# A change to a kernel

A Trainium2 kernel in raw Bass. Each change is traced through the code before it is run; then its result is given, and at the end why.

## The inputs

The reference program's inputs, by name, type and shape:

~~~text
x: float32 [16, 112, 256]
ctx_1024: float32 [16, 375, 256]
mask_1x1xSxS2_if1: int32 [1, 1, 112, 375]
mask_BxS2_bf1: bool [16, 375]
L0_attn_Wqkv: float32 [256, 768]
L0_attn_bqkv: float32 [768]
L0_attn_Wproj: float32 [256, 256]
L0_attn_bproj: float32 [256]
L0_attn_gamma: float32 []
L0_xattn_W_q: float32 [256, 256]
L0_xattn_W_k: float32 [256, 256]
L0_xattn_W_v: float32 [256, 256]
L0_xattn_W_o: float32 [256, 256]
L0_ffn_gate_w: float32 [256, 8]
L0_ffn_gate_b: float32 [8]
L0_ffn_w1: float32 [8, 256, 1024]
L0_ffn_b1: float32 [8, 1024]
L0_ffn_w2: float32 [8, 1024, 256]
L0_ffn_b2: float32 [8, 256]
L0_ffn_ws1: float32 [256, 1024]
L0_ffn_bs1: float32 [1024]
L0_ffn_ws2: float32 [1024, 256]
L0_ffn_bs2: float32 [256]
L1_attn_Wq: float32 [256, 256]
L1_attn_bq: float32 [256]
L1_attn_Wk: float32 [256, 256]
L1_attn_bk: float32 [256]
L1_attn_Wv: float32 [256, 256]
L1_attn_bv: float32 [256]
L1_attn_Wo: float32 [256, 256]
L1_attn_bo: float32 [256]
L1_attn_J_attn: float32 [16, 16, 16]
L1_attn_lambda_attn: float32 []
L1_xattn_W_q: float32 [256, 256]
L1_xattn_b_q: float32 [256]
L1_xattn_W_kv: float32 [256, 512]
L1_xattn_b_kv: float32 [512]
L1_xattn_W_o: float32 [256, 256]
L1_xattn_b_o: float32 [256]
L1_ffn_q_w: float32 [1024, 256]
L1_ffn_k_w: float32 [1024, 256]
L1_ffn_v_w: float32 [64, 256, 128]
L1_ffn_o_w: float32 [64, 128, 256]
L1_ffn_sel_v_w: float32 [64, 256]
L1_ffn_sel_o_w: float32 [64, 256]
L1_ffn_route_scale: float32 [1]
~~~

## The kernel

This version passes the check below. Parts that the changes do not touch are left out, as marked.

~~~python
from contextlib import ExitStack
import concourse.bass as bass
from concourse import mybir
F32 = mybir.dt.float32
F32R = mybir.dt.float32r
U8 = mybir.dt.uint8
I32 = mybir.dt.int32
BF16 = mybir.dt.bfloat16
ALU = mybir.AluOpType
ACT = mybir.ActivationFunctionType
AX = mybir.AxisListType
B, T, D = 16, 112, 256
TOK = B * T
P = 128
DC = D // P
# ... lines 16 to 19 left out
CT = CB * T
ST = 2 * P
H, HD = 16, 16
# ... lines 23 to 36 left out
    def sb(self, name, shape, dt=F32):
        return self.stack.enter_context(self.nc.sbuf_tensor(f"{self.name}_{name}", shape, dt))
# ... lines 39 to 42 left out
    def sem(self, name):
        self.sems.append(self.nc.alloc_semaphore(f"{self.name}_{name}"))
        return self.sems[-1]
# ... lines 46 to 48 left out
    def __init__(self, engine, sem, base=0):
        self.engine, self.sem, self.base, self.n = engine, sem, base, 0
    def link(self, instruction, passed=None):
        self.n += 1
        instruction.then_inc(self.sem, 1)
        if passed is None:
            self.engine.wait_ge(self.sem, self.base + self.n)
        else:
            wait_apart(self.engine, passed, (self.sem, self.base + self.n))
def wait(engine, sem, count):
    if not isinstance(count, int) or count > 0:
        engine.wait_ge(sem, count)
def wait_apart(engine, passed, *waits):
    for sem, count in waits:
        wait(engine, sem, count)
    if not all(isinstance(count, int) for sem, count in waits):
# ... lines 65 to 73 left out
def stage_load(nc, x_in, x, xt, ident, pairs, gate):
    with Stage(nc, "load") as s:
        ps = s.banks("ps", 4)
        loaded = [s.sem(f"loaded{c}") for c in range(NC)]
        pairs_loaded, ident_zero, ident_ready = s.sem("pairs_loaded"), s.sem("ident_zero"), s.sem("ident_ready")
        transposed, xt_ready = s.sem("transposed"), s.sem("xt_ready")
# ... lines 80 to 90 left out
        def _(pool):
            pool.memset(ident[:], 0.0).then_inc(ident_zero, 1)
            pool.wait_ge(ident_zero, 1)
            pool.affine_select(out=ident[:], in_=ident[:], compare_op=ALU.not_equal, fill=1.0, base=0,
                               pattern=[[-1, P]], channel_multiplier=1).then_inc(ident_ready, 1)
# ... lines 96 to 115 left out
def stage_decay_attention(nc, x, xt, ident, w, wp, qk_bias, v_bias, y_bias, gam, ahead):
    with Stage(nc, "decay") as s:
# ... lines 118 to 121 left out
        qk = s.sb("qk", [P, 4, CT])
# ... lines 123 to 137 left out
        ps = s.banks("ps", 8)
# ... lines 139 to 141 left out
        xs_ready, qk_done, v_done, qk_ready = (s.sem(n) for n in ("xs_ready", "qk_done", "v_done", "qk_ready"))
        chain = s.sem("chain")
        s_done, shifted, exped, normed = s.sem("s_done"), s.sem("shifted"), s.sem("exped"), s.sem("normed")
        t_done, pt_ready, o_done, o_ready = (s.sem(n) for n in ("t_done", "pt_ready", "o_done", "o_ready"))
        y_done, var_ready, rstd_ready, xn_ready = (s.sem(n) for n in ("y_done", "var_ready", "rstd_ready", "xn_ready"))
        xt_done, xt_ready, x_stored = s.sem("xt_done"), s.sem("xt_ready"), s.sem("x_stored")
# ... lines 148 to 159 left out
        def _(pool):
# ... lines 161 to 166 left out
            pool.affine_select(out=mask[:], in_=mask[:], compare_op=ALU.is_ge, fill=0.0, base=0,
                               pattern=[[-1, T]], channel_multiplier=1).then_inc(mask_ready, 1)
# ... lines 169 to 174 left out
        def _(pe):
# ... lines 176 to 198 left out
            def step(c, first, last_chunk):
# ... lines 200 to 213 left out
                if not last_chunk:
                    pe.wait_ge(qk_ready, 4 * c + 8)
# ... lines 216 to 232 left out
        def _(act):
            def queries_keys(c):
                for m in range(4):
                    act.wait_ge(qk_done, 4 * c + m + 1)
                    if m == 0:
                        wait(act, s_done, c)
                    nc.scalar.activation(qk[:, m, :], ps[:, m, 0:CT], ACT.Identity,
                                         bias=qk_bias[:, m:m + 1]).then_inc(qk_ready, 1)
            def store_turned(c):
                for d in range(DC):
                    wait_apart(act, act_passed, (xt_done, DC * c + d + 1))
                    nc.scalar.copy(xt[:, d, ds(c * CT, CT)], ps[:, 4 + d, 0:CT]).then_inc(xt_ready, 1)
            def step(c, first, last_chunk):
# ... lines 246 to 251 left out
                nc.scalar.activation(e[:], sc[:], ACT.Exp, scale=1.0 / 16.0).then_inc(exped, 1)
# ... lines 253 to 264 left out
        def _(dve):
# ... lines 266 to 269 left out
            def step(c, first, last_chunk):
                ch = Chain(dve, chain, CB + c * CHAIN)
                dve.wait_ge(s_done, c + 1)
# ... lines 273 to 280 left out
                nc.vector.tensor_tensor(pr[:], e[:], ri[:].unsqueeze(2).broadcast_to([T, CB, T]),
                                        ALU.mult).then_inc(normed, 1)
# ... lines 283 to 298 left out
                if not first:
                    dve.wait_ge(xt_done, DC * c)
# ... lines 301 to 303 left out
                last.then_inc(xn_ready, 1)
# ... lines 305 to 310 left out
def stage_cross_attention(nc, name, x, xt, ident, ctx, wraw, w_loaded, cx_raw, ctx_loaded, transposed, constants,
                          const_loaded, mask, mask_by_batch, ahead):
    with Stage(nc, name) as s:
# ... lines 314 to 317 left out
        qk_bias, v_bias, o_bias = constants or (s.sb("qk_bias", [P, 2, DC]), s.sb("v_bias", [P, D]), s.sb("o_bias", [T, D]))
# ... lines 319 to 322 left out
        ks = s.sb("ks", [P, 2 * DC, S2], F32R)
        qs = s.sb("qs", [P, 2 * DC, T], F32R)
# ... lines 325 to 347 left out
        ps = s.banks("ps", 8)
        FRONT, SCORES, TURNED, OUT, TAIL = 0, 2, 4, 6, 7
        dve_passed, sp_passed, pool_passed = s.sem("dve_passed"), s.sem("sp_passed"), s.sem("pool_passed")
        w_turned, w_ready = s.sem("w_turned"), s.sem("w_ready")
        const_ready, mask_ready, v_zero = (s.sem(n) for n in ("const_ready", "mask_ready", "v_zero"))
# ... lines 353 to 355 left out
        q_stacked, k_stacked = s.sem("q_stacked"), s.sem("k_stacked")
        x_stored = s.sem("x_stored")
        s_done, s_max, exped, t_done = (s.sem(n) for n in ("s_done", "s_max", "exped", "t_done"))
# ... lines 359 to 361 left out
        xn_ready, xt_done, xt_ready, chain = (s.sem(n) for n in ("xn_ready", "xt_done", "xt_ready", "chain"))
# ... lines 363 to 410 left out
        def _(sp):
# ... lines 412 to 420 left out
            def store(b, parity):
# ... lines 422 to 426 left out
                wait_apart(sp, sp_passed, (k_stacked, (b - 1) * K_PARTS * 16))
                sp.dma_start(k_dram[parity][:].rearrange("(c p) s -> p c s", p=P), ks[:].bitcast(F32))\
                    .then_inc(k_stored, 16)
            def stack(b, parity):
                wait_apart(sp, sp_passed, (q_stored, (b + 1) * 16))
                wait_apart(sp, sp_passed, (s_done, (b - 1) * H))
                if isinstance(b, int) and b < 2:
                    sp.wait_ge(stack_zero, 1)
                for part, source in enumerate((0, 0, D)):
                    for i in range(2):
                        r = part * PAIR + i * HD
                        sp.dma_start(q[parity][r:r + HD, :, i, :].bitcast(F32),
                                     q_dram[parity][source:source + D, :]
                                     .rearrange("(j i d) t -> i d j t", i=2, d=HD)[i]).then_inc(q_stacked, 16)
                wait_apart(sp, sp_passed, (k_stored, (b + 1) * 16))
                for part, source in enumerate((0, D, 0)):
                    sp.dma_start(kk[parity][part * PAIR:(part + 1) * PAIR, :, 0:S2].bitcast(F32),
                                 k_dram[parity][source:source + D, :].rearrange("(j r) s -> r j s", r=PAIR))\
                        .then_inc(k_stacked, 16)
# ... lines 446 to 476 left out
        def _(pool):
# ... lines 478 to 488 left out
            pool.memset(half[:], -0.5).then_inc(const_ready, 1)
# ... lines 490 to 500 left out
            def normalise(b):
                pool.wait_ge(var_ready, b + 1)
                pool.tensor_tensor(rstd[:], var[:], half[:], ALU.pow).then_inc(rstd_ready, 1)
                pool.wait_ge(xn_ready, b + 1)
                pool.tensor_copy(x[:, ds(b, 1), :], xn[:].unsqueeze(1)).then_inc(x_stored, 1)
# ... lines 506 to 508 left out
        def _(pe):
# ... lines 510 to 518 left out
            def front(g, parity, u):
                bank = ps[:, FRONT + bank_of(u), :]
                wait_front_read(pe, g, u - 2)
                if u in (C0, C1):
                    c = u - C0
                    if u == C0:
                        pe.wait_ge(ctx_loaded[parity], (g + 1 - parity) * 8 + 16)
                    for t in range(KT):
                        last = nc.tensor.transpose(bank[:, t * KP:(t + 1) * KP],
                                                   cx_raw[parity][:, t, c * P:(c + 1) * P], ident[0:KP, 0:KP])
                elif u in (V0, V1, V2):
                    t = u - V0
                    for k in range(DC):
                        last = nc.tensor.matmul(bank[0:KP, 0:D], cx[:, k, t * KP:(t + 1) * KP], w[VW][:, k, :],
                                                start=k == 0, stop=k == DC - 1)
                elif u == Q:
                    for m in range(DC):
                        for k in range(DC):
                            last = nc.tensor.matmul(bank[:, m * T:(m + 1) * T],
                                                    w[QW][:, k, m * P:(m + 1) * P], xt[:, k, ds((g + 1) * T, T)],
                                                    start=k == 0, stop=k == DC - 1)
                else:
                    if u == K0:
                        pe.wait_ge(f_act, act_count(g, C1))
                    for k in range(DC):
                        last = nc.tensor.matmul(bank[:, 0:S2], w[KW][:, k, (u - K0) * P:(u - K0 + 1) * P], cx[:, k, :],
                                                start=k == 0, stop=k == DC - 1)
                last.then_inc(f_done, 1)
            def scores(b, parity, h):
                if h == 0:
                    wait_front_read(pe, b, V2)
                    pe.wait_ge(q_stacked, (b + 1) * Q_PARTS * 16)
                    pe.wait_ge(k_stacked, (b + 1) * K_PARTS * 16)
                wait(pe, s_max, b * H + h - 1)
                nc.tensor.matmul(ps[0:T, SCORES + h % 2, 0:KEYS], q[parity][:, h // 2, h % 2, :],
                                 kk[parity][:, h // 2, :], start=True, stop=True).then_inc(s_done, 1)
# ... lines 555 to 572 left out
            def tail(b, part):
# ... lines 574 to 590 left out
                else:
                    pe.wait_ge(xn_ready, b + 1)
                    for k in range(DC):
                        last = nc.tensor.transpose(ps[:, TAIL, k * T:(k + 1) * T], xn[:, k * P:(k + 1) * P], ident[0:T, 0:T])
                    last.then_inc(xt_done, 1)
# ... lines 596 to 626 left out
        def _(act):
# ... lines 628 to 633 left out
            act.wait_ge(const_ready, 1)
            def front(g, u):
                act.wait_ge(f_done, done_count(g, u))
                bank = ps[:, FRONT + bank_of(u), :]
                if u in (C0, C1):
                    nc.scalar.copy(cx[:, u - C0, :], bank[:, 0:S2]).then_inc(f_act, 1)
                elif u == Q:
                    wait(act, q_stored, (g + 1) * 16)
                    for m in range(DC):
                        last = nc.scalar.activation(qs[:, m, :], bank[:, m * T:(m + 1) * T], ACT.Identity,
                                                    bias=qk_bias[:, 0, m:m + 1])
                    last.then_inc(f_act, 1)
                else:
                    wait(act, k_stored, (g + 1) * 16)
                    nc.scalar.activation(ks[:, u - K0, :], bank[:, 0:S2], ACT.Identity,
                                         bias=qk_bias[:, 1, u - K0:u - K0 + 1]).then_inc(f_act, 1)
            def exponent(b, parity, h):
                act.wait_ge(s_max, b * H + h + 1)
                wait(act, t_done, b * H + h - NB + 1)
                nc.scalar.activation(pr[:, h % NB, :], sc[:, h % NB, :], ACT.Exp, bias=mn[parity][:, h:h + 1],
                                     scale=-1.0, accum_out=rs[parity][:, h:h + 1]).then_inc(exped, 1)
# ... lines 655 to 658 left out
            def tail(b, part):
# ... lines 660 to 666 left out
                else:
                    act.wait_ge(xt_done, b + 1)
                    nc.scalar.copy(xt[:, :, ds(b * T, T)], ps[:, TAIL, 0:DC * T].rearrange("p (a b) -> p a b", a=DC))\
                        .then_inc(xt_ready, 1)
# ... lines 671 to 697 left out
        def _(dve):
            pre = Chain(dve, chain)
            dve.wait_ge(const_ready, 1)
# ... lines 701 to 708 left out
            def front(g, parity, u):
                bank = ps[:, FRONT + bank_of(u), :]
                if u in (V0, V1, V2):
                    dve.wait_ge(f_done, done_count(g, u))
                    wait(dve, pv_done, (g - 1) * QUADS)
                    last = nc.vector.tensor_add(vv[parity][:, u - V0, :, 0:HD],
                                                bank[0:KP, 0:D].rearrange("p (h d) -> p h d", d=HD),
                                                v_bias[0:KP].rearrange("p (h d) -> p h d", d=HD))
                else:
                    dve.wait_ge(f_act, act_count(g, u))
                    if u == Q:
                        for m in range(DC):
                            last = nc.vector.scalar_tensor_tensor(out=qs[:, DC + m, :], in0=bank[:, m * T:(m + 1) * T],
                                                                  scalar=qk_bias[:, 0, m:m + 1],
                                                                  in1=qs[:, m, :].bitcast(F32),
                                                                  op0=ALU.add, op1=ALU.subtract)
                    else:
                        last = nc.vector.scalar_tensor_tensor(out=ks[:, DC + u - K0, :], in0=bank[:, 0:S2],
                                                              scalar=qk_bias[:, 1, u - K0:u - K0 + 1],
                                                              in1=ks[:, u - K0, :].bitcast(F32),
                                                              op0=ALU.add, op1=ALU.subtract)
                last.then_inc(f_dve, 1)
            def maximum(b, parity, h):
                wait_apart(dve, dve_passed, (s_done, b * H + h + 1), (exped, b * H + h - NB + 1))
                mask_of = masked[parity if mask_by_batch else 0]
                nc.vector.tensor_tensor_reduce(out=sc[:, h % NB, :], in0=ps[0:T, SCORES + h % 2, 0:S2], in1=mask_of[:],
                                               scale=-0.25, scalar=3e38, op0=ALU.add, op1=ALU.min,
# ... lines 736 to 740 left out
            def tail(b, parity, part, ch):
                if part == 0:
# ... lines 743 to 745 left out
                    nc.vector.tensor_tensor(otok[:], ps[0:T, TAIL, :].rearrange("p (h e) -> p h e", e=32)[:, :, 0:HD],
                                            ri[:].unsqueeze(2).broadcast_to([T, H, HD]), ALU.mult).then_inc(otok_ready, 1)
# ... lines 748 to 754 left out
                else:
                    dve.wait_ge(rstd_ready, b + 1)
                    wait(dve, x_stored, b)
                    nc.vector.tensor_scalar(xn[:], y[:], mv[:, 0:1], rstd[:], ALU.subtract, ALU.mult).then_inc(xn_ready, 1)
            TAIL_AT = {7: 0, 11: 1, 13: 2}
            FRONT_AT = {5: V0, 6: V1, 7: V2, 11: Q, 13: K0, 15: K1}
            def batch(b, parity, kind):
                first, units = kind == "first", units_of(kind)
                ch = Chain(dve, chain, before if first else before + (b - 1) * CHAIN)
                for i in range(H):
# ... lines 765 to 767 left out
                    if FRONT_AT.get(i) in units:
                        u = FRONT_AT[i]
                        front(b + 1, 1 - parity if u in (V0, V1, V2) else parity, u)
                    if not first and i in TAIL_AT:
                        tail(b - 1, 1 - parity, TAIL_AT[i], ch)
                    if (i - EL) % 2 == 0:
                        if i >= EL:
                            evacuate(b, i - EL)
                        elif not first:
                            evacuate(b - 1, i - EL + H)
                assert ch.n == (0 if first else CHAIN), ch.n
            for u in (Q, K0, K1):
                front(-1, 0, u)
            for u in (V0, V1, V2, Q, K0, K1):
                front(0, 0 if u in (V0, V1, V2) else 1, u)
# ... lines 783 to 785 left out
                    evacuate(B - 1, h)
            ch = Chain(dve, chain, before + (B - 1) * CHAIN)
            for part in range(3):
                tail(B - 1, 1, part, ch)
def stage_coupled_attention(nc, x, xt, ident, wraw, w_loaded, constants, const_loaded, J, ahead, ahead_turned):
    with Stage(nc, "coupled") as s:
        QW, KW, VW, OW = range(4)
# ... lines 793 to 810 stand in the diff
        mx = s.sb("mx", [T, NB, GH])
        pr = s.sb("pr", [T, NB, GH, T])
        rs = [s.sb(f"rs{b}", [T, H]) for b in range(2)]
        pt = s.sb("pt", [T, NB, GH, T])
        osb = s.sb("osb", [P, 4 * T])
        ri = s.sb("ri", [T, H])
        otok = s.sb("otok", [T, H, HD])
# ... lines 818 to 821 left out
        var = s.sb("var", [T, 1])
        rstd = s.sb("rstd", [T, 1])
        xn = s.sb("xn", [T, D])
        ps = s.banks("ps", 8)
        FRONT, SCORES, TURNED, OUT, TAIL = 0, 2, 4, 6, 7
        dve_passed, J_loaded = s.sem("dve_passed"), s.sem("J_loaded")
# ... lines 828 to 839 stand in the diff
        def over_batches(engine, batch):
            batch(0, 0, 0, False)
            batch(1, 1, 1, False)
            with engine.Fori(0, (B - 4) // 2) as i:
                batch(i * 2 + 2, 0, 2, False)
                batch(i * 2 + 3, 1, 2, False)
            batch(B - 2, 0, 2, False)
            batch(B - 1, 1, 2, True)
        @block.sync
        def _(sp):
# ... lines 850 to 856 stand in the diff
            for tile, source, sem in ahead_turned:
                sp.dma_start(tile, source).then_inc(sem, 16)
        @block.gpsimd
        def _(pool):
            c = Chain(pool, pool_chain)
            pool.memset(Jd[:], 0.0).then_inc(J_zero, 1)
            pool.memset(half[:], -0.5)
            for b in range(2):
                last = pool.memset(vv[b][:], 0.0)
# ... lines 866 to 874 stand in the diff
                pool.wait_ge(xn_ready, b + 1)
                pool.tensor_copy(x[:, ds(b, 1), :], xn[:].unsqueeze(1)).then_inc(x_stored, 1)
            def batch(b, parity, before, last):
                if before:
                    normalise(b - 1)
            over_batches(pool, batch)
            normalise(B - 1)
        @block.tensor
        def _(pe):
# ... lines 884 to 891 left out
            def front(b, parity, u, which=(0, 1)):
                bank = ps[:, FRONT + u % 2, :]
                if u == 0:
                    pe.wait_ge(xs_ready, b + 1)
                    wait(pe, qj_ready, b)
                    for n in which:
                        for m in range(DC):
                            for k in range(DC):
                                last = nc.tensor.matmul(bank[:, (n * DC + m) * T:(n * DC + m + 1) * T],
                                                        w[(QW, KW)[n]][:, k, m * P:(m + 1) * P], xs[:, k, :],
                                                        start=k == 0, stop=k == DC - 1)
                    if 1 in which:
                        last.then_inc(qk_done, 1)
                elif u == 1:
                    wait(pe, v_ready, b)
                    for k in range(DC):
                        last = nc.tensor.matmul(bank[0:T, 0:D], xs[:, k, :], w[VW][:, k, :],
# ... lines 909 to 915 stand in the diff
                        last = nc.tensor.matmul(bank[:, m * T:(m + 1) * T], Jd[:, m, :], qn[:, m, :], start=True, stop=True)
                    last.then_inc(j_done, 1)
# ... lines 918 to 932 stand in the diff
                for j in range(GH):
                    last = nc.tensor.transpose(ps[0:T, TURNED + g % 2, j * T:(j + 1) * T], pr[:, g % NB, j, :], ident[0:T, 0:T])
                last.then_inc(t_done, 1)
            def values(b, parity, g):
                pe.wait_ge(pt_ready, b * G + g + 1)
                if g == 0:
                    wait(pe, o_read, b)
                    pe.wait_ge(v_ready, b + 1)
                for j in range(GH):
                    last = nc.tensor.matmul(ps[j * 32:j * 32 + 32, OUT, g * T:(g + 1) * T], vv[parity][:, g * GH + j, :],
                                            pt[:, g % NB, j, :], start=True, stop=True)
                last.then_inc(pv_done, 1)
            def tail(b, part):
# ... lines 946 to 950 left out
                elif part == 1:
# ... lines 952 to 956 left out
                elif part == 2:
# ... lines 958 to 962 left out
                else:
                    pe.wait_ge(xn_ready, b + 1)
                    for k in range(DC):
                        last = nc.tensor.transpose(ps[:, TAIL, k * T:(k + 1) * T], xn[:, k * P:(k + 1) * P], ident[0:T, 0:T])
                    last.then_inc(xt_done, 1)
            for u in range(3):
                front(0, 0, u)
            def steps(b, parity, before, last):
                for g in range(G):
# ... lines 972 to 976 left out
                    if g == 0:
# ... lines 978 to 981 left out
                        if not last:
                            front(b + 1, 1 - parity, 0, (0,))
                        if before:
                            values(b - 1, 1 - parity, G - 1)
                        if not last:
                            front(b + 1, 1 - parity, 0, (1,))
                    else:
                        if not last and g < 3:
                            front(b + 1, 1 - parity, g)
# ... lines 991 to 995 left out
            turn(B - 1, G - 1)
            tail(B - 2, 3)
            values(B - 1, 1, G - 2)
            values(B - 1, 1, G - 1)
# ... lines 1000 to 1002 left out
        def _(act):
            for n in range(4):
                act.wait_ge(w_turned, n + 1)
                nc.scalar.copy(w[n][:].rearrange("p a b -> p (a b)"), ps[:, n, :]).then_inc(w_ready, 1)
            act.wait_ge(const_ready, 2)
            def front(b, parity, u):
                bank = ps[:, FRONT + u % 2, :]
                if u == 0:
                    wait(act, v_done, b)
# ... lines 1012 to 1038 stand in the diff
                wait(act, t_done, b * G + g - NB + 1)
                wait(act, summed, b * G + g - NB + 1)
                nc.scalar.activation(pr[:, g % NB], sc[:, g % NB], ACT.Exp, scale=0.25).then_inc(exped, 1)
            def evacuate(b, g):
                act.wait_ge(t_done, b * G + g + 1)
                wait(act, pv_done, b * G + g - NB + 1)
                nc.scalar.copy(pt[:, g % NB].rearrange("p a b -> p (a b)"), ps[0:T, TURNED + g % 2, 0:GH * T])\
                    .then_inc(pt_ready, 1)
            def tail(b, part):
                if part == 0:
                    act.wait_ge(pv_done, b * G + G)
                    wait(act, t1_done, b)
                    nc.scalar.copy(osb[:], ps[:, OUT, 0:4 * T]).then_inc(o_read, 1)
                elif part == 1:
                    act.wait_ge(t2_done, b + 1)
                    nc.scalar.copy(o[:].rearrange("p a b -> p (a b)"), ps[:, TAIL, 0:DC * T]).then_inc(o_ready, 1)
                else:
                    act.wait_ge(xt_done, b + 1)
                    nc.scalar.copy(xt[:, :, ds(b * T, T)], ps[:, TAIL, 0:DC * T].rearrange("p (a b) -> p a b", a=DC))\
                        .then_inc(xt_ready, 1)
            def batch(b, parity, before, last):
                for g in range(G):
                    if not last and g == 0:
                        front(b + 1, 1 - parity, 0)
                    exponent(b, g)
                    if g >= 1:
                        evacuate(b, g - 1)
                    elif before:
                        evacuate(b - 1, G - 1)
                    if g == 0 and before == 2:
                        tail(b - 2, 2)
# ... lines 1070 to 1080 stand in the diff
            tail(B - 2, 2)
            for part in range(3):
                tail(B - 1, part)
        @block.vector
        def _(dve):
            dve.wait_ge(const_loaded, 16 * LOADS)
            nc.vector.tensor_scalar_mul(lam4[:], lam4[:], 4.0).then_inc(const_ready, 1)
            dve.wait_ge(const_ready, 2)
            dve.wait_ge(v_zero, 1)
            def front(b, parity, u):
                if u == 0:
                    dve.wait_ge(v_done, b + 1)
# ... lines 1093 to 1101 stand in the diff
                bank = ps[0:T, SCORES + g % 2, 0:GH * T].rearrange("p (a b) -> p a b", a=GH)
                ch.link(nc.vector.reduce_max(mx[:, g % NB], bank, axis=AX.X))
                wait(dve, exped, b * G + g - NB + 1)
                nc.vector.tensor_tensor(sc[:, g % NB], bank, mx[:, g % NB].unsqueeze(2).broadcast_to([T, GH, T]),
                                        ALU.subtract).then_inc(shifted, 1)
            def total(b, parity, g):
                dve.wait_ge(exped, b * G + g + 1)
                nc.vector.reduce_sum(rs[parity][:, g * GH:(g + 1) * GH], pr[:, g % NB], axis=AX.X).then_inc(summed, 1)
            def tail(b, parity, part, ch):
                if part == 0:
                    dve.wait_ge(summed, b * G + G)
                    ch.link(nc.vector.reciprocal(ri[:], rs[parity][:]))
                    dve.wait_ge(t1_done, b + 1)
                    nc.vector.tensor_tensor(otok[:], ps[0:T, TAIL, :].rearrange("p (h e) -> p h e", e=32)[:, :, 0:HD],
                                            ri[:].unsqueeze(2).broadcast_to([T, H, HD]), ALU.mult).then_inc(otok_ready, 1)
                elif part == 1:
                    ch.link(nc.vector.tensor_add(y[:].unsqueeze(1), x[:, ds(b, 1), :], o_bias[:].unsqueeze(1)))
# ... lines 1119 to 1123 left out
                else:
                    dve.wait_ge(rstd_ready, b + 1)
                    wait(dve, x_stored, b)
                    nc.vector.tensor_scalar(xn[:], y[:], mv[:, 0:1], rstd[:], ALU.subtract, ALU.mult).then_inc(xn_ready, 1)
            def batch(b, parity, before, last):
                ch = Chain(dve, chain, b * CHAIN - 5 if before else 0)
                for g in range(G):
                    if g == 0 and before == 2:
                        tail(b - 2, parity, 2, ch)
                    shift(b, g, ch)
                    if g >= 1:
                        total(b, parity, g - 1)
                    elif before:
                        total(b - 1, 1 - parity, G - 1)
                    if before and g == 1:
                        tail(b - 1, 1 - parity, 0, ch)
                    if not last and g in (1, 2):
                        front(b + 1, 1 - parity, g - 1)
                    if before and g == 3:
                        tail(b - 1, 1 - parity, 1, ch)
            for u in range(2):
                front(0, 0, u)
            over_batches(dve, batch)
            total(B - 1, 1, G - 1)
            ch = Chain(dve, chain, B * CHAIN - 5)
            tail(B - 2, 0, 2, ch)
            for part in range(3):
                tail(B - 1, 1, part, ch)
def split_tokens(nc, act, dve, xt, xh, xl, high_ready, low_ready):
    for c in range(NC):
        cols = slice(c * CT, (c + 1) * CT)
# ... lines 1155 to 1159 left out
def top_two(nc, chain, ramp, values, best, second, sel1, sel2, work, groups, E):
    def wide(v):
        return v[:].unsqueeze(2).broadcast_to([T, groups, E])
    for n, (top, sel) in enumerate(((best, sel1), (second, sel2))):
        chain.link(nc.vector.reduce_max(top[:], values[:], axis=AX.X))
        yield
        chain.link(nc.vector.tensor_tensor(sel[:], values[:], wide(top), ALU.is_equal))
        yield
        chain.link(nc.vector.tensor_tensor(sel[:], sel[:], ramp[:].unsqueeze(1).broadcast_to([T, groups, E]), ALU.mult))
        yield
        chain.link(nc.vector.reduce_max(work[:], sel[:], axis=AX.X))
        yield
        chain.link(nc.vector.tensor_tensor(sel[:], sel[:], wide(work), ALU.is_equal))
        yield
        if n == 0:
            chain.link(nc.vector.scalar_tensor_tensor(out=values[:], in0=sel[:], scalar=-3e38, in1=values[:],
# ... lines 1176 to 1179 left out
def stage_experts(nc, x, xt, ident, gw, gb, w1_raw, w2_raw, gates_loaded, w1_loaded, w2_loaded, x_acc, in_place, ahead,
                  w1, b1, w2, b2, ws1, bs1, ws2, bs2):
    E, _, HID = w1.shape
    HT = HID // P
# ... lines 1184 to 1191 left out
    with Stage(nc, "experts") as s:
# ... lines 1193 to 1197 left out
        before, ones = s.sb("before", [T, T]), s.sb("ones", [T, T])
# ... lines 1199 to 1202 left out
        sel1, sel2, both, place, scan0, scan1 = (
            s.sb(n, [T, B, E]) for n in ("sel1", "sel2", "both", "place", "scan0", "scan1"))
# ... lines 1205 to 1233 left out
        ps = s.banks("ps", 8)
        b_loaded, b_turned, b_ready = (s.sem(n) for n in ("b_loaded", "b_turned", "b_ready"))
        const_chain, const_ready = s.sem("const_chain"), s.sem("const_ready")
# ... lines 1237 to 1252 left out
        half_ready, norm_chain, var_ready, rstd_ready, x_ready, xt_done, xt_ready = (
            s.sem(n) for n in ("half_ready", "norm_chain", "var_ready", "rstd_ready", "x_ready", "xt_done", "xt_ready"))
# ... lines 1255 to 1278 left out
        def at(when, n, j):
# ... lines 1280 to 1330 left out
        def _(pool):
# ... lines 1332 to 1346 left out
            pool.affine_select(out=before[:], in_=before[:], compare_op=ALU.is_gt, fill=0.0, base=0,
                               pattern=[[1, T]], channel_multiplier=-1).then_inc(const_ready, 1)
# ... lines 1349 to 1377 left out
        def _(pe):
# ... lines 1379 to 1429 left out
            def count():
                pe.wait_ge(const_ready, 1)
# ... lines 1432 to 1444 left out
            def turn_y(n):
# ... lines 1446 to 1450 left out
                rows_of = T if tile_of(n) is None else P
# ... lines 1452 to 1487 left out
            for c in range(NC):
                pe.wait_ge(x_ready, c + 1)
                wait(pe, xt_ready, (c - 1) * DC)
                for k in range(DC):
# ... lines 1492 to 1494 left out
                    last.then_inc(xt_done, 1)
        @block.scalar
        def _(act):
# ... lines 1498 to 1527 left out
            for n in range(ITEMS + 1):
# ... lines 1529 to 1533 left out
                for j in range(HT):
                    if n < ITEMS:
                        act.wait_ge(up_done, n * HT + j + 1)
                        wait(act, h_ready, n * HT + j - 1)
                        bias = b1_all[:, E * HT + j:E * HT + j + 1] if t is None else b1c[n % 2][:, j:j + 1]
# ... lines 1539 to 1568 left out
            for c in range(NC):
                for k in range(DC):
                    act.wait_ge(xt_done, c * DC + k + 1)
                    nc.scalar.copy(xt[:, k, c * CT:(c + 1) * CT], ps[:, (DOWN, UP)[c % 2] + k, 0:CT]).then_inc(xt_ready, 1)
        @block.vector
        def _(dve):
            def routing():
                c = Chain(dve, route_chain)
                dve.wait_ge(const_ready, 1)
# ... lines 1578 to 1681 left out
            def take_down(n):
# ... lines 1683 to 1685 left out
                if tile_of(n) is None:
                    c = chunk_of(n)
                    nc.vector.tensor_tensor(y_t[:], banks, xt[:, :, c * CT:(c + 1) * CT], ALU.add).then_inc(y_read, 1)
# ... lines 1689 to 1724 left out
            def scale(c):
# ... lines 1726 to 1777 left out
def stage_switch_logits(nc, xt, xh, xl, ident, sel_rows, loaded, ex):
    with Stage(nc, "switchlogits") as s:
        sel = s.sb("sel", [P, DC, P])
        ps = s.banks("ps", 5)
# ... lines 1782 to 1798 left out
        def _(act):
# ... lines 1800 to 1802 left out
            for c in range(NC):
                act.wait_ge(logits_done, c + 1)
                nc.scalar.activation(ex[:, c * CB:(c + 1) * CB, :].rearrange("p a b -> p (a b)"), ps[0:T, c, :], ACT.Exp,
                                     scale=-1.0)
# ... lines 1807 to 1881 left out
    ch.link(nc.vector.scalar_tensor_tensor(out=place[:], in0=z[:].unsqueeze(1).broadcast_to([T, B, E]),
                                           scalar=float(ST), in1=place[:], op0=ALU.mult, op1=ALU.add))
# ... lines 1884 to 1892 left out
def stage_switch(nc, x, xt, xh, xl, ident, v_raw, v_loaded, qk_raw, qk_loaded, q_w, k_w, v_w, o_w, route_scale, ex,
# ... lines 1894 to 1898 left out
    HALVES = 2 * B
# ... lines 1900 to 1902 left out
    with Stage(nc, "switch") as s:
        scale = s.sb("scale", [T, 1])
        ramp = s.sb("ramp", [T, E])
        before, ones = s.sb("before", [T, T]), s.sb("ones", [T, T])
# ... lines 1907 to 1912 left out
        both, place, scan0, scan1 = (s.sb(n, [T, B, E]) for n in ("both", "place", "scan0", "scan1"))
# ... lines 1914 to 1923 left out
        qk = xt
# ... lines 1925 to 1939 left out
        ps = s.banks("ps", 8)
        VALUES, TILE_Y, TILE_X, QUERIES, COUNTS, SCORES, TURNED = 0, 2, 3, 4, 5, 6, 7
# ... lines 1942 to 1963 left out
        def tiles_at(when, p, b, n):
            at = p * HALVES + 2 * b + n
# ... lines 1966 to 2028 left out
        def _(pool):
# ... lines 2030 to 2036 left out
            pool.affine_select(out=before[:], in_=before[:], compare_op=ALU.is_gt, fill=0.0, base=0,
                               pattern=[[1, T]], channel_multiplier=-1).then_inc(const_ready, 1)
            def scatter(n):
# ... lines 2040 to 2046 left out
                for j in range(CB):
                    for k in range(2):
                        at = bass.IndirectOffsetOnAxis(ap=slot[:, h, k, c * CB + j:c * CB + j + 1], axis=0)
                        pool.indirect_dma_start(out=slots_x[h % 2], out_offset=at, in_=ctx[n % 2][:, j, :], in_offset=None)\
                            .then_inc(scattered[n % 2], 16)
            def fetch(j):
# ... lines 2053 to 2057 left out
                for k in range(2):
                    at = bass.IndirectOffsetOnAxis(ap=slot[:, h, k, b:b + 1], axis=0)
# ... lines 2060 to 2070 left out
        def _(pe):
# ... lines 2072 to 2099 left out
            def count(h):
# ... lines 2101 to 2103 left out
                rows_of = both[:].rearrange("p b e -> p (b e)")
# ... lines 2105 to 2148 left out
            for p in range(PERIODS):
                for b in range(B):
                    at = attended(p, b)
# ... lines 2152 to 2335 left out
        half_ready, chain, var_ready, rstd_ready, y_ready, stored = (
            s.sem(n) for n in ("half_ready", "chain", "var_ready", "rstd_ready", "y_ready", "stored"))
# ... lines 2338 to 2415 left out
                qk_bias, gamma = f.sb("qk_bias", [P, 4]), f.sb("gamma", [T, 1])
# ... lines 2417 to 2493 left out
~~~

## The check

Each version is built for the chip and then run in the instruction-level simulator with its race detector on. The run must end, and the outputs must be finite and agree with the reference within bounds. A version can fail by a data race, a semaphore race, a deadlock, NaN or inf, wrong values, a read of memory that it has not written, or a refusal by the build. The simulator fills memory that was never written with NaN and refuses most reads of bytes that still belong to an earlier tile.

## Change 1, to the kernel above

~~~diff
--- before.py
+++ after.py
@@ -793,18 +793,17 @@
         GH = 4
         G = H // GH
         HP = P // HD
+        HALF = P // 2
         w = [s.sb(f"w{n}", [P, DC, D]) for n in range(4)]
         qk_bias, v_bias, o_bias, lam4 = constants
         Jd = s.sb("Jd", [P, DC, P])
-        head_mask = s.sb("head_mask", [P, HP])
+        head_mask = s.sb("head_mask", [P, 2, GH])
         half = s.sb("half", [T, 1])
         xs = s.sb("xs", [P, DC, T])
-        k32 = s.sb("k32", [P, DC, T])
         qn = s.sb("qn", [P, DC, T])
-        q = [s.sb(f"q{b}", [P, DC, T]) for b in range(2)]
-        qj = [s.sb(f"qj{b}", [P, DC, T]) for b in range(2)]
-        km = [s.sb(f"km{b}", [P, DC, HP, T]) for b in range(2)]
-        knm = [s.sb(f"knm{b}", [P, DC, HP, T]) for b in range(2)]
+        qs = [s.sb(f"qs{b}", [P, DC, 2, T]) for b in range(2)]
+        ks = s.sb("ks", [P, DC, 2, T])
+        km = [s.sb(f"km{b}", [P, DC, 2, GH, T]) for b in range(2)]
         vv = [s.sb(f"v{b}", [T, H, 32]) for b in range(2)]
         NB = 2
         sc = s.sb("sc", [T, NB, GH, T])
@@ -828,12 +827,13 @@
         w_turned, w_ready, J_zero = (s.sem(n) for n in ("w_turned", "w_ready", "J_zero"))
         pool_chain, const_ready, v_zero, x_stored = (s.sem(n) for n in ("pool_chain", "const_ready", "v_zero", "x_stored"))
         xs_ready, qk_done, v_done, j_done = (s.sem(n) for n in ("xs_ready", "qk_done", "v_done", "j_done"))
-        qk_ready, tanh_ready, v_ready, qj_ready, k_ready = (s.sem(n) for n in ("qk_ready", "tanh_ready", "v_ready", "qj_ready", "k_ready"))
+        ks_ready, tanh_ready, v_ready, qj_ready, k_ready = (s.sem(n) for n in ("ks_ready", "tanh_ready", "v_ready", "qj_ready", "k_ready"))
         s_done, shifted, exped, summed, t_done, pt_ready, pv_done = (
             s.sem(n) for n in ("s_done", "shifted", "exped", "summed", "t_done", "pt_ready", "pv_done"))
         o_read, t1_done, otok_ready, t2_done = (s.sem(n) for n in ("o_read", "t1_done", "otok_ready", "t2_done"))
         o_ready, y_done, var_ready, rstd_ready = (s.sem(n) for n in ("o_ready", "y_done", "var_ready", "rstd_ready"))
-        xn_ready, xt_done, xt_ready, chain = (s.sem(n) for n in ("xn_ready", "xt_done", "xt_ready", "chain"))
+        xn_ready, xt_done, xt_ready, chain, k_stacked = (
+            s.sem(n) for n in ("xn_ready", "xt_done", "xt_ready", "chain", "k_stacked"))
         CHAIN = G + 5
         LOADS = 2 * DC + 3
         block = s.block()
@@ -850,7 +850,8 @@
             sp.wait_ge(J_zero, 1)
             for h in range(H):
                 r = h % HP * HD
-                sp.dma_start(Jd[r:r + HD, h // HP, r:r + HD], J[h]).then_inc(J_loaded, 16)
+                at = (r + HALF) % P
+                sp.dma_start(Jd[r:r + HD, h // HP, at:at + HD], J[h]).then_inc(J_loaded, 16)
             for tile, source, sem in ahead:
                 sp.dma_start(tile, source).then_inc(sem, 16)
             sp.wait_ge(w_ready, 4)
@@ -866,9 +867,10 @@
             last.then_inc(v_zero, 1)
             c.link(pool.memset(head_mask[:], 1.0))
             c.link(pool.affine_select(out=head_mask[:], in_=head_mask[:], compare_op=ALU.is_ge, fill=0.0, base=0,
-                                      pattern=[[-HD, HP]], channel_multiplier=1))
-            pool.affine_select(out=head_mask[:], in_=head_mask[:], compare_op=ALU.is_ge, fill=0.0, base=HD - 1,
-                               pattern=[[HD, HP]], channel_multiplier=-1).then_inc(const_ready, 1)
+                                      pattern=[[-HALF, 2], [-HD, GH]], channel_multiplier=1))
+            c.link(pool.affine_select(out=head_mask[:], in_=head_mask[:], compare_op=ALU.is_ge, fill=0.0, base=HD - 1,
+                                      pattern=[[HALF, 2], [HD, GH]], channel_multiplier=-1))
+            pool.tensor_tensor(head_mask[:, 0, :], head_mask[:, 0, :], head_mask[:, 1, :], ALU.add).then_inc(const_ready, 1)
             def normalise(b):
                 pool.wait_ge(var_ready, b + 1)
                 pool.tensor_tensor(rstd[:], var[:], half[:], ALU.pow).then_inc(rstd_ready, 1)
@@ -909,7 +911,7 @@
                                                 start=k == 0, stop=k == DC - 1)
                     last.then_inc(v_done, 1)
                 else:
-                    pe.wait_ge(tanh_ready, 2 * b + 1)
+                    pe.wait_ge(tanh_ready, b + 1)
                     if isinstance(b, int) and b == 0:
                         pe.wait_ge(J_loaded, 16 * H)
                     for m in range(DC):
@@ -918,15 +920,11 @@
             def scores(b, parity, g):
                 if g == 0:
                     pe.wait_ge(k_ready, b + 1)
-                    pe.wait_ge(tanh_ready, 2 * b + 2)
                     pe.wait_ge(qj_ready, b + 1)
                 wait(pe, shifted, b * G + g - 1)
-                c, h = g * GH // HP, g * GH % HP
-                bank = ps[0:T, SCORES + g % 2, 0:GH * T]
-                nc.tensor.matmul(bank, q[parity][:, c, :], km[parity][:, c, h:h + GH, :].rearrange("p a b -> p (a b)"),
-                                 start=True, stop=False)
-                nc.tensor.matmul(bank, qj[parity][:, c, :], knm[parity][:, c, h:h + GH, :].rearrange("p a b -> p (a b)"),
-                                 start=False, stop=True).then_inc(s_done, 1)
+                nc.tensor.matmul(ps[0:T, SCORES + g % 2, 0:GH * T], qs[parity][:, g // 2, g % 2, :],
+                                 km[parity][:, g // 2, g % 2].rearrange("p a b -> p (a b)"),
+                                 start=True, stop=True).then_inc(s_done, 1)
             def turn(b, g):
                 pe.wait_ge(exped, b * G + g + 1)
                 wait(pe, pt_ready, b * G + g - 1)
@@ -1012,27 +1010,36 @@
                     nc.scalar.copy(xs[:], xt[:, :, ds(b * T, T)]).then_inc(xs_ready, 1)
                 elif u == 1:
                     act.wait_ge(qk_done, b + 1)
+                    for m in range(DC):
+                        nc.scalar.activation(qn[:, m, :], bank0[:, m * T:(m + 1) * T], ACT.Tanh, bias=qk_bias[:, 0, m:m + 1])
+                    for m in range(DC):
+                        for i in range(2):
+                            half_rows = slice(i * HALF, (i + 1) * HALF)
+                            last = nc.scalar.activation(qs[parity][half_rows, m, i, :], bank0[half_rows, m * T:(m + 1) * T],
+                                                        ACT.Identity, bias=qk_bias[half_rows, 0, m:m + 1])
+                    last.then_inc(tanh_ready, 1)
+                elif u == 2:
                     wait(act, k_ready, b)
-                    wait(act, tanh_ready, 2 * b)
                     for m in range(DC):
-                        nc.scalar.activation(q[parity][:, m, :], bank0[:, m * T:(m + 1) * T], ACT.Identity,
-                                             bias=qk_bias[:, 0, m:m + 1])
-                    for m in range(DC):
-                        last = nc.scalar.activation(k32[:, m, :], bank0[:, (DC + m) * T:(DC + m + 1) * T], ACT.Identity,
-                                                    bias=qk_bias[:, 1, m:m + 1])
-                    last.then_inc(qk_ready, 1)
-                    act.wait_ge(qk_ready, b + 1)
-                    nc.scalar.activation(qn[:], q[parity][:], ACT.Tanh).then_inc(tanh_ready, 1)
-                elif u in (2, 3):
-                    wait(act, s_done, (b - 1) * G)
-                    for h in range((u - 2) * HP // 2, (u - 1) * HP // 2):
-                        last = nc.scalar.activation(knm[parity][:, :, h, :], k32[:], ACT.Tanh, scale=head_mask[:, h:h + 1])
-                    if u == 3:
-                        last.then_inc(tanh_ready, 1)
+                        for i in range(2):
+                            half_rows = slice(i * HALF, (i + 1) * HALF)
+                            last = nc.scalar.activation(ks[half_rows, m, i, :],
+                                                        bank0[half_rows, (DC + m) * T:(DC + m + 1) * T],
+                                                        ACT.Identity, bias=qk_bias[half_rows, 1, m:m + 1])
+                    last.then_inc(k_stacked, 1)
+                    act.wait_ge(k_stacked, b + 1)
+                    for i in range(2):
+                        last = nc.scalar.activation(ks[(1 - i) * HALF:(2 - i) * HALF, :, i, :],
+                                                    ks[i * HALF:(i + 1) * HALF, :, i, :], ACT.Tanh)
+                    last.then_inc(ks_ready, 1)
                 else:
                     act.wait_ge(j_done, b + 1)
-                    nc.scalar.activation(qj[parity][:].rearrange("p a b -> p (a b)"), bank0[:, 0:DC * T], ACT.Identity,
-                                         scale=lam4[:]).then_inc(qj_ready, 1)
+                    for i in range(2):
+                        half_rows = slice((1 - i) * HALF, (2 - i) * HALF)
+                        last = nc.scalar.activation(qs[parity][half_rows, :, i, :],
+                                                    bank0[half_rows, 0:DC * T].rearrange("p (a b) -> p a b", a=DC),
+                                                    ACT.Identity, scale=lam4[half_rows])
+                    last.then_inc(qj_ready, 1)
             bank0 = ps[:, FRONT, :]
             def exponent(b, g):
                 act.wait_ge(shifted, b * G + g + 1)
@@ -1070,11 +1077,11 @@
                     if g == 0 and before:
                         tail(b - 1, 0)
                     if not last:
-                        for u in ((), (1, 2), (4, 3), ())[g]:
+                        for u in ((), (1, 2), (3,), ())[g]:
                             front(b + 1, 1 - parity, u)
                     if before and g == 2:
                         tail(b - 1, 1)
-            for u in (0, 1, 2, 4, 3):
+            for u in range(4):
                 front(0, 0, u)
             over_batches(act, batch)
             evacuate(B - 1, G - 1)
@@ -1093,9 +1100,9 @@
                     nc.vector.tensor_add(vv[parity][:, :, 0:HD], ps[0:T, FRONT + 1, 0:D].rearrange("p (h d) -> p h d", d=HD),
                                          v_bias[:].rearrange("p (h d) -> p h d", d=HD)).then_inc(v_ready, 1)
                 else:
-                    dve.wait_ge(qk_ready, b + 1)
-                    for h in range(HP):
-                        last = nc.vector.tensor_scalar(km[parity][:, :, h, :], k32[:], head_mask[:, h:h + 1], None, ALU.mult)
+                    dve.wait_ge(ks_ready, b + 1)
+                    for h in range(GH):
+                        last = nc.vector.tensor_scalar(km[parity][:, :, :, h, :], ks[:], head_mask[:, 0, h:h + 1], None, ALU.mult)
                     last.then_inc(k_ready, 1)
             def shift(b, g, ch):
                 dve.wait_ge(s_done, b * G + g + 1)
~~~

### Trace

**1. Hunks in order.**
- Tiles: `head_mask` becomes [P,2,GH]. `k32`, `q`, `qj` and `knm` go. `qs` (two [P,DC,2,T]) and `ks` [P,DC,2,T] arrive. `km` becomes [P,DC,2,GH,T].
- Semaphores: `qk_ready` is replaced by `ks_ready`, and `k_stacked` is new.
- SP: J blocks land in Jd at columns `at = (r + HALF) % P`.
- Pool: two selects over [2,GH], a third link, then an add of the two halves.
- PE front u=2: waits for `tanh_ready` b+1 instead of 2b+1.
- PE scores: one matmul per group instead of two.
- ACT front: u=1 makes `qn` and the q half of `qs`; u=2 makes `ks`; u=3 makes the qj half of `qs`.
- ACT schedule: `((), (1, 2), (3,), ())`, prologue `range(4)`.
- DVE: `km` is built from `ks`, GH instructions instead of HP.

**2. Mask.** With p the partition, the first select keeps p - 64a - 16h >= 0 and the second keeps 15 - p + 64a + 16h >= 0. Entry (a,h) is therefore 1 exactly for p in [64a+16h, 64a+16h+15]. Adding a=1 into a=0 gives 1 where (p % 64)//16 == h. The second select now ends in `c.link`, which waits for it before the add reads. The add carries the `const_ready` increment that DVE needs (`dve.wait_ge(const_ready, 2)`, lam4 being the other one). The mask is right and ordered.

**3. Arithmetic of the stacked product.** Take head 5: chunk 0, i=1, h=1, r=80. Its J block sits at rows 80:96, columns (80+64)%128=16:32, so the J matmul puts its result on output rows 16:32. In u=3 with i=1, `half_rows` is 0:64 and `qs[0:64,:,1,:]` takes those rows times lam4. `qs[64:128,0,1,:]` holds q. `ks[64:128,:,1,:]` holds k, and its tanh goes to `ks[0:64,:,1,:]`. Mask column 1 keeps rows 16:32 and 80:96. The one matmul sums q·k and 4λ·(Jq)·tanh k for head 5. Group g=1 reads chunk 0, half 1, heads 4 to 7. The values agree with the former pair of matmuls.

**4. Initialised before read?** `qs` rows of half i come from u=1, and the other half from u=3. `ks` is filled by the four Identity writes and the two Tanh writes. Scores wait for `k_ready` and `qj_ready`, both b+1, and ACT, a strict FIFO, reaches the qj write after the q write. No hole remains.

**5. Operand rules and space.** Half slices start at partitions 0 and 64 with 64 rows. Bias and scale are sliced by the same rows as their input. Tanh reads one half and writes the other, without overlap. DVE uses 128 rows and at most three free dimensions. Per partition, 896+1792+1792+14336=18816 bytes go beyond the retained `km`, and 3584+1792=5376 arrive. Space shrinks.

**6. Same-engine read after write in u=2.** `last.then_inc(k_stacked, 1)` and `act.wait_ge(k_stacked, b + 1)` stand between the Identity writes and the Tanh. One increment per batch gives 1, 2, 3, which matches.

**7. Reuse of `ks`, `qn`, `qs`, `km`.**
- `ks`: `wait(act, k_ready, b)` covers the DVE reads of batch b-1. DVE itself had waited for `ks_ready` b, so the older Tanh is covered as well.
- `qn`: ACT passed `j_done` b in u=3 of the previous batch, so PE has read it.
- `qs`: front(b+1) follows exponent(b,1), which waits for `shifted` 4b+2. DVE raises that after `s_done` 4b+2, beyond all scores of b-1, the last readers of that parity.
- `km`: DVE front(b+1,·,1) follows shift(b,2), hence `s_done` 4b+3. The dropped `s_done` wait is covered too.

**8. PSUM bank FRONT.** PE uses `bank = ps[:, FRONT + u % 2, :]`. Unit 0 puts q in columns 0:224 and k in 224:448 of bank 0. Unit 2 is again bank 0, columns 0:224. Does every ACT read of bank 0 end before the J matmul? Previously the chain was q reads, k reads, `qk_ready`, Tanh, `tanh_ready`, so PE's wait covered the k reads. Now `tanh_ready` is raised at the end of u=1, after the q reads only. The k reads, `bank0[half_rows, (DC + m) * T:(DC + m + 1) * T]`, come in u=2, later in ACT's queue.

**9. Does another line order them?** For b=0, PE runs `for u in range(3): front(0, 0, u)`. Before the J matmul it waits for `tanh_ready` 1 and `J_loaded` 256. `J_loaded` comes from SP DMAs and has no tie to ACT's k reads. ACT goes from u=1 into u=2, where `k_ready` 0 is no wait, and starts four reads of bank 0. PE may write bank 0 on all four quadrants meanwhile. `k_stacked` and `ks_ready` are never awaited by PE here, and `k_ready` only in scores, after this front.

**10. A middle trip.** For b=5 building 6, ACT runs fronts 1 and 2 after exponent(5,1). The printed PE branch calls front(6,·,2) at g=2, gated by `tanh_ready` 7. An unseen turn or scores call before it could order more in the loop (lines 972 to 976 are left out), but nothing of that kind exists in the prologue, where the printed calls are complete.

**11. Is it harmful with disjoint columns?** The data bytes do not overlap, so k would survive in a model that looks at bytes alone. The Trainium skill's PSUM page says that TensorE writing and ScalarE reading one bank in one 32-partition quadrant collide even at disjoint columns, and that guarding must be by bank and quadrant. This is a real unordered bank access.

**12. Other order and deadlock.** PE front u=0 of the next batch waits for `qj_ready` b, which follows both k and qj reads on ACT. The u=3 wait for `j_done` b+1 needs only `tanh_ready` from u=1. DVE's `ks_ready` comes from ACT step g=1, before DVE's need at g=2. The printed lines form no cycle.

**13. Weighing.** The algebra, initialisation, SBUF reuse and counts close. The one open place is bank 0: PE's J matmul against ACT's k reads, unordered already in the prologue. The forecast is a race report as a PSUM bank conflict. The remaining doubt is whether the detector flags disjoint columns.

Verdict before the run: it fails with a data race (chance of passing: 24 in 100).

### Result

The version failed with a data race.

~~~text
PsumBankConflict: PSUM bank conflict (core 0): PE WRITE(coupled_ps) and the earlier Activation READ(coupled_ps) both use PSUM bank 0, partitions 0-31, and nothing orders them: the earlier instruction is Activation instruction #1006 and engine PE is only synchronized with Activation instructions through #1003.
Prior Instruction I-12061 : ACT Activation out=[dt.float32@coupled_ks_set+224:[[448, 64], [1, 112]]] in=[dt.float32@coupled_ps_set+336:[[4096, 64], [1, 112]], dt.float32@all_qk_bias1_set+3:[[4, 64], [1, 1]], 1, 0] func=ActivationFunctionType.Identity 
Current Instruction I-11484 :  PE Matmult wait:S[coupled_J_loaded]>=256 out=[dt.float32@coupled_ps_set:[[4096, 128], [1, 112]]] in=[dt.float32@coupled_qn_set:[[224, 128], [1, 112]], dt.float32@coupled_Jd_set:[[256, 128], [1, 128]]] start_tensor_calc=True stop_tensor_calc=True tile_size=(128, 128) tile_position=(0, 0) 
~~~

## Trying a fix

Steps 8 and 9 found it: `tanh_ready` sits on Activation #1003, while #1006 is the k read with m=1, i=0 (offset 336). PE's J matmul needs every k read finished; `k_stacked` on the next instruction supplies that without waiting for the tanh writes.

~~~diff
--- before.py
+++ after.py
@@ -913,4 +913,5 @@
                 else:
                     pe.wait_ge(tanh_ready, b + 1)
+                    pe.wait_ge(k_stacked, b + 1)
                     if isinstance(b, int) and b == 0:
                         pe.wait_ge(J_loaded, 16 * H)
~~~

`k_stacked` reaches b+1 on the last k read, so all bank 0 reads precede the J matmul. ACT raises it before waiting for `j_done`, and its own `k_ready` wait concerns earlier batches, so no cycle appears. The next increment follows `j_done`, hence PE's wait, which excludes a semaphore race. No tile or semaphore is added. The remaining risk is a fault later in the run, in left-out lines or in values, that the first report hid. Chance of passing: 90 in 100.

The patched version passed the check.

The run confirms that the wait on `k_stacked` removes the reported conflict and that nothing else in the check fails; the patched version was not run on a chip. The patch cures the fault: PE's J matmul now follows the last of the four k reads of its batch and does not wait for the Tanh writes to `ks`. It gives up the overlap of that matmul with the k reads. The wait on `tanh_ready` is now redundant, since ACT raises it earlier. The printed lines show no other place to mend.

## Why change 1 failed

In the kernel before the change, ACT read both q and k from bank 0 before the Tanh that raised `tanh_ready`, so PE's wait for 2b+1 protected the k reads too.

The deciding rule is stated by the message and by the Trainium skill's PSUM page: TensorE writing and ScalarE reading one bank and quadrant must be ordered, even at disjoint columns. That page measured the error and wrong read data, so a chip would be harmed when the two overlap (not run here).

The trace in hindsight. Steps 8 and 9 decided it, and the patched version bears them out.

Two steps are false in part. Step 3, "4λ·(Jq)·tanh k": the code multiplies Jd with `qn`, and a matmul transposes its stationary operand, so the term is 4λ·(Jᵀ tanh q)·tanh k. Step 12, "needs only `tanh_ready` from u=1": for b=0 PE also waits for `J_loaded` 256, as step 9 had said.

The byte sums 18816 and 5376 recount correctly. Step 10 named left-out lines and claimed nothing from them; the prologue sufficed. The result settles step 13's doubt: the detector flags disjoint columns of one bank. No second fault showed in the run of the patched version.

To carry over. When reads of a PSUM bank are moved behind the increment that lets TensorE write that bank again, check that TensorE still waits for some increment that follows every read of the bank in the quadrants it writes, disjoint columns included.
